# A change to a kernel

A Trainium2 kernel in raw Bass. Each change is traced through the code before it is run; then its result is given, and at the end why.

## The inputs

From the reference program:

~~~python
kernel_name = 'mk_prb_d1_jaxref_r4_9d404d'
_drawn_inputs = setup_inputs
def setup_inputs(seed: int=0):
    np.random.seed(seed)
    _w = jnp.asarray
    def _L0_attn_setup():
        import jax, jax.numpy as jnp
        import numpy as np
        B, S, HID = (1, 512, 1024)
        NH, NKV = (32, 8)
        HD = HID // NH
        GROUPS = NH // NKV
        ROPE_THETA = 10000.0
        def _rope_cos_sin(seq_len, head_dim, dtype=jnp.float32):
            inv_freq = 1.0 / ROPE_THETA ** (jnp.arange(0, head_dim, 2, dtype=jnp.float32) / head_dim)
            t = jnp.arange(seq_len, dtype=jnp.float32)
            freqs = jnp.outer(t, inv_freq)
            emb = jnp.concatenate([freqs, freqs], axis=-1)
            return (jnp.cos(emb).astype(dtype), jnp.sin(emb).astype(dtype))
        def _rotate_half(x):
            x1, x2 = jnp.split(x, 2, axis=-1)
            return jnp.concatenate([-x2, x1], axis=-1)
        def _apply_rope(x, cos, sin):
            return x * cos[None, None] + _rotate_half(x) * sin[None, None]
        key = jax.random.key(seed)
        k1, k2, k3, k4, k5 = jax.random.split(key, 5)
        return {'hidden_states': jax.random.normal(k1, (B, S, HID), jnp.float32), 'Wq': jax.random.normal(k2, (NH * HD, HID), jnp.float32) * 0.02, 'Wk': jax.random.normal(k3, (NKV * HD, HID), jnp.float32) * 0.02, 'Wv': jax.random.normal(k4, (NKV * HD, HID), jnp.float32) * 0.02, 'Wo': jax.random.normal(k5, (HID, NH * HD), jnp.float32) * 0.02}
    _L0_attn_in = _L0_attn_setup()
    def _L0_ffn_setup():
        import jax, jax.numpy as jnp
        import numpy as np
        B, S, D, O, E, R = (2, 1024, 1024, 1024, 8, 16)
        TOP_K = 2
        SCALING = 32.0 / 16.0
        key = jax.random.key(seed)
        k = jax.random.split(key, 6)
        x = jax.random.normal(k[0], (B, S, D), dtype=jnp.float32)
        W_base = jax.random.normal(k[1], (O, D), dtype=jnp.float32) * 0.02
        b_base = jax.random.normal(k[2], (O,), dtype=jnp.float32) * 0.02
        W_router = jax.random.normal(k[3], (E, D), dtype=jnp.float32) * 0.01
        lora_A = jax.random.normal(k[4], (E, R, D), dtype=jnp.float32) * (1.0 / np.sqrt(D))
        lora_B = jax.random.normal(k[5], (E, O, R), dtype=jnp.float32) * 0.02
        return {'x': x, 'W_base': W_base, 'b_base': b_base, 'W_router': W_router, 'lora_A': lora_A, 'lora_B': lora_B}
    _L0_ffn_in = _L0_ffn_setup()
    _d = {'L0_attn_hidden_states': _L0_attn_in['hidden_states'], 'L0_attn_Wq': _L0_attn_in['Wq'], 'L0_attn_Wk': _L0_attn_in['Wk'], 'L0_attn_Wv': _L0_attn_in['Wv'], 'L0_attn_Wo': _L0_attn_in['Wo'], 'L0_ffn_W_base': _L0_ffn_in['W_base'], 'L0_ffn_b_base': _L0_ffn_in['b_base'], 'L0_ffn_W_router': _L0_ffn_in['W_router'], 'L0_ffn_lora_A': _L0_ffn_in['lora_A'], 'L0_ffn_lora_B': _L0_ffn_in['lora_B']}
    _x0 = _d['L0_attn_hidden_states']
    _d['L0_attn_hidden_states'] = jax.random.normal(jax.random.fold_in(jax.random.key(seed), 1), (2, 2048, 1024), dtype=_x0.dtype)
    del _x0
    return _d
def setup_inputs(seed=0):
    import zlib
    import numpy as np
    out = dict(_drawn_inputs(seed))
    spreads = {}
    factors = {'L0_attn_Wq': 5.396, 'L0_attn_Wk': 4.622, 'L0_ffn_b_base': 3.438}
    for name, (base, spread) in spreads.items():
        noise = np.random.default_rng([zlib.crc32(name.encode()), seed]).standard_normal(out[name].shape)
        drawn = base * np.exp(spread * noise) if base else spread * noise
        out[name] = jnp.asarray(drawn.astype(out[name].dtype))
    for name, factor in factors.items():
        out[name] = (out[name] * factor).astype(out[name].dtype)
    return out
~~~

## The kernel

This version passes the check below. Parts that the changes do not touch are left out, as marked.

~~~python
from contextlib import ExitStack
import concourse.bass as bass
from concourse import mybir
F32 = mybir.dt.float32
F32R = mybir.dt.float32r
BF16 = mybir.dt.bfloat16
U32 = mybir.dt.uint32
ALU = mybir.AluOpType
ACT = mybir.ActivationFunctionType
AX = mybir.AxisListType
P = 128
BATCH, SEQ, HID = 2, 2048, 1024
NH, NKV, HD = 32, 8, 32
GQ = NH // NKV
# ... lines 15 to 21 left out
BANK = 512
QKH = NH + NKV
FT = QKH * HD // P
GROUPS = BATCH * NKV
CH = SEQ // BANK
KTILES = SEQ // P
PER = BANK // P
# ... lines 29 to 31 left out
MROW = 3 * HD
KROWS = MROW + 2
ADW = EXPERTS * RANK
ARW = ADW + EXPERTS
REST = 3 * P
FIRST = HID - 2 * REST
# ... lines 38 to 40 left out
    def sb(self, name, shape, dtype):
        return self.ctx.enter_context(self.nc.sbuf_tensor(f"{self.tag}_{name}", shape, dtype))
# ... lines 43 to 63 left out
def project_qkv(nc, x, wq, wk, wv, rope, ident_d, q_s, k_s, v_s):
    with ExitStack() as ctx:
        s = Scope(nc, ctx, "p1")
        NAT = 4
# ... lines 68 to 119 left out
        BANKS = QKVW // BANK
        heads_in = [(c * BANK // HD, min((c + 1) * BANK // HD, QKH)) for c in range(BANKS)]
        w_ps = [tp[:], qkv[:, 0:KT * P], ft[:, 0:KT * P]]
        WPS = len(w_ps)
        block = ctx.enter_context(nc.Block())
        @block.sync
        def _(sp):
# ... lines 127 to 131 left out
            for n, (w, r, _) in enumerate(weights):
# ... lines 133 to 179 left out
        def _(act):
            for n, (_, _, col) in enumerate(weights):
# ... lines 182 to 209 left out
        def _(pe):
            pe.wait_ge(consts_in, 16)
            for n in range(NW):
# ... lines 213 to 216 left out
                for k in range(KT):
                    mm = pe.transpose(w_ps[n % WPS][:, k * P:(k + 1) * P], w_nat[:, n % NAT, k * P:(k + 1) * P], ident[:])
                mm.then_inc(w_tp, 1)
            def turn_x(n, u):
# ... lines 221 to 227 left out
                for k in range(KT):
                    mm = pe.transpose(tp[:, k * P:(k + 1) * P], x_t[:, u, k * P:(k + 1) * P], ident[:])
                mm.then_inc(tp_ok, 1)
            def products(n, u, c):
# ... lines 232 to 239 left out
                for k in range(KT):
                    mm = three_passes(pe, qkv[:, cols], xt_hi[:, u, k, :], xt_lo[:, u, k, :],
                                      w_hi[:, k, cols], w_lo[:, k, cols], k == 0, k == KT - 1)
                mm.then_inc(mm_ok, 1)
            def turn_f(n):
# ... lines 245 to 248 left out
                for f in range(FT):
                    mm = pe.transpose(ft[:, f * P:(f + 1) * P], rot[:, f * P:(f + 1) * P], ident[:])
                mm.then_inc(ft_ok, 1)
            turn_x(0, 0)
            def tile(n, u):
                products(n, u, 0)
                if not before(n, 1):
                    turn_f(n - 1)
                products(n, u, 1)
                if not (isinstance(n, int) and n == TILES - 1):
                    turn_x(n + 1, 1 - u)
                products(n, u, 2)
            by_pairs(pe, TILES, tile)
            turn_f(TILES - 1)
        @block.vector
        def _(dve):
            def split_weights(n):
                col = weights[n][2]
                dve.wait_ge(w_hi_ok, n + 1)
                dve.tensor_tensor(w_lo[:, :, col:col + P], w_ps[n % WPS].rearrange("p (k c) -> p k c", k=KT),
                                  w_hi[:, :, col:col + P].bitcast(F32), ALU.subtract).then_inc(w_lo_ok, 1)
            def normalise(n, u):
                dve.wait_ge(x_in[u], 8 * (n - u) + 16)
                for c in range(HID // BANK):
                    dve.bn_stats(bn[:, u, c, :], x_t[:, u, c * BANK:(c + 1) * BANK]).then_inc(bn_ok, 1)
                wait_alone(dve, bn_ok, 2 * n + 2, waited)
                dve.bn_aggr(mean_var[:, u, :], bn[:, u].rearrange("p c s -> p (c s)")).then_inc(agg_ok, 1)
                dve.wait_ge(agg_ok, n + 1)
                dve.wait_ge(rstd_ok, n + 1)
                dve.tensor_scalar(x_t[:, u, :], x_t[:, u, :], mean_var[:, u, 0:1], rstd[:, u:u + 1],
                                  ALU.subtract, ALU.mult).then_inc(xn_ok, 1)
            def x_lo(n, u):
                dve.wait_ge(xh_ok, n + 1)
                dve.tensor_tensor(xt_lo[:, u].rearrange("p k c -> p (k c)"), tp[:],
                                  xt_hi[:, u].rearrange("p k c -> p (k c)").bitcast(F32),
                                  ALU.subtract).then_inc(xl_ok, 1)
            def rotary(n, u, c):
                h0, h1 = heads_in[c]
                dve.wait_ge(mm_ok, BANKS * n + c + 1)
                if c == 0 and not before(n, 1):
                    dve.wait_ge(rot_ok, n)
                q = qkv[:, h0 * HD:h1 * HD].rearrange("p (h d) -> p h d", d=HD)
                table = rope_t[:, bass.ds(n, 1), :]
                wide = lambda a, b: table[:, :, a:b].broadcast_to([P, h1 - h0, b - a])
                dve.tensor_tensor(by_cos[:, h0:h1, :], q, wide(0, HD), ALU.mult)
                dve.tensor_tensor(by_sin[:, h0:h1, 0:HALF], q[:, :, HALF:HD], wide(HD, HD + HALF), ALU.mult)
                dve.tensor_tensor(by_sin[:, h0:h1, HALF:HD], q[:, :, 0:HALF], wide(HD + HALF, 2 * HD),
                                  ALU.mult).then_inc(cs_ok, 1)
            def f_lo_sub(n):
                dve.wait_ge(fh_ok, n + 1)
                dve.tensor_tensor(f_lo[:].rearrange("p f c -> p (f c)"), ft[:, 0:FT * P],
                                  f_hi[:].rearrange("p f c -> p (f c)").bitcast(F32), ALU.subtract).then_inc(fl_ok, 1)
            for n in range(NW):
                if n == NW - 2:
                    normalise(0, 0)
                split_weights(n)
            x_lo(0, 0)
            dve.wait_ge(rope_in, 16)
            def tile(n, u):
                if not (isinstance(n, int) and n == TILES - 1):
                    normalise(n + 1, 1 - u)
                rotary(n, u, 0)
                if not before(n, 1):
                    f_lo_sub(n - 1)
                rotary(n, u, 1)
                if not (isinstance(n, int) and n == TILES - 1):
                    x_lo(n + 1, 1 - u)
                rotary(n, u, 2)
            by_pairs(dve, TILES, tile)
# ... lines 318 to 335 stand in the diff
LAST = [STEPS.index((c, PER * (c + 1) - 1)) for c in range(CH)]
BANKS = [(t, bank) for t, (c, j) in enumerate(STEPS) for bank in step_banks(c, j)]
NB = len(BANKS)
ENDS = [max(b for b in range(NB) if BANKS[b][0] == t) for t in range(NS)]
STARTS = [min(b for b in range(NB) if BANKS[b][0] == t) for t in range(NS)]
RING = 3
AHEAD = 3
NP = 8
CHAIN = 6
def max_order():
    uses, due = [], []
    for i in range(KTILES):
        for bank in max_banks(i):
            uses.append(bank)
            if due and due[0][0] == len(uses):
                uses.append(("turn", due.pop(0)[1]))
        if i % PER == PER - 1:
            due.append((len(uses) + CHAIN, i // PER))
    return uses + [("turn", c) for _, c in due]
ORDER = max_order()
N_USES = len(ORDER)
N_PIECES = sum(use[0] != "turn" for use in ORDER)
assert N_USES % RING == 0
def count(kind, n):
    return sum((use[0] == "turn") == (kind == "turn") for use in ORDER[:n])
def piece_done(i):
    return 1 + max(count("piece", n) for n, use in enumerate(ORDER) if use[0] != "turn" and use[1] == i)
def take_after(i):
    end = 1 + max(n for n, use in enumerate(ORDER) if use[0] != "turn" and use[1] == i)
# ... lines 365 to 388 stand in the diff
    for c in range(CH):
        for j in range(0, PER * (c + 1), PER):
            t = STEPS.index((c, j))
            if c == CH - 1 and j == PER * c:
                for k in range(PER):
                    summed.setdefault(t + k, []).append(t + k)
                continue
            pool_adds = PER - 1 if c < CH - 1 or j == PER * c else PER - 2
            for k in range(1, 1 + pool_adds):
                added[t + k] = t
            if pool_adds < PER - 1:
                summed.setdefault(t + PER + 1, []).append(t + PER - 1)
            summed.setdefault(t + PER + 2, []).append(t)
    return added, summed
ADDED, SUMMED = sum_schedule()
ADDS = sorted(ADDED)
SUMS = [x for t in sorted(SUMMED) for x in SUMMED[t]]
EVENTS = [e for t in range(NS) for e in [("weigh", t)] + [("sum", x) for x in SUMMED.get(t, [])]]
NE = len(EVENTS)
CHUNK_SUMS = [[x for x in SUMS if STEPS[x][0] == c] for c in range(CH)]
NORM_AT = [next(t for t in range(NS) if CHUNK_SUMS[c][-1] in SUMMED.get(t, [])) + 1 for c in range(CH - 1)]
HALVES_AT = [t + 2 for t in NORM_AT]
LOADS = 7
def weighed(t):
    return EVENTS.index(("weigh", t)) + 1
def summed(t):
    return EVENTS.index(("sum", t)) + 1
def left(t):
    taken = [weighed(t)]
    if t in SUMS:
        taken.append(summed(t))
    if t in ADDED:
        taken.append(summed(ADDED[t]))
    return max(taken)
def wait_after_start(eng, sem, value):
    if not (isinstance(value, int) and value <= 0):
        eng.wait_ge(sem, value)
def attention(nc, q_s, k_s, v_s, ident_d, mask_d, o_s):
    with ExitStack() as ctx:
        s = Scope(nc, ctx, "p2")
        ident = s.sb("ident", [P, P], F32)
        identb = s.sb("identb", [P, P], BF16)
        masks_f = s.sb("masks_f", [P, 2, P], F32)
        masks = s.sb("masks", [P, 2, GQ, P], BF16)
        ones = s.sb("ones", [P, HD], F32)
        q_st = [s.sb(f"q_st{u}", [P, GQ, SEQ], F32R) for u in range(2)]
# ... lines 435 to 441 stand in the diff
        o_raw = s.sb("o_raw", [P, 2, BANK], F32)
        sum_t = s.sb("sum_t", [P, BANK], F32)
        recip_t = s.sb("recip_t", [P, BANK // HD], F32)
        o_n = s.sb("o_n", [P, 2, BANK], F32)
        o_hi = s.sb("o_hi", [P, 2, BANK], F32R)
        o_lo = s.sb("o_lo", [P, 2, BANK], F32R)
        st = s.ps("st", [P, RING, BANK])
        sm = s.ps("sm", [P, RING, BANK])
        o_ps = s.ps("o", [P, BANK])
        sum_ps = s.ps("sum", [P, BANK])
        consts_in = s.sem("consts_in")
        waited = s.sem("waited")
        set_ok = s.sem("set_ok")
        cast_ok = s.sem("cast_ok")
        loaded = [[s.sem(f"loaded{u}{c}") for c in range(CH)] for u in range(2)]
        sm_ok = s.sem("sm_ok")
        piece_used = s.sem("piece_used")
        turn_used = s.sem("turn_used")
        stage_ok = s.sem("stage_ok")
        m_hi_ok = s.sem("m_hi_ok")
        m_in = [s.sem("m_in0"), s.sem("m_in1")]
        st_ok = s.sem("st_ok")
        p_ok = s.sem("p_ok")
        v_ok = s.sem("v_ok")
        add_ok = s.sem("add_ok")
        o_left = s.sem("o_left")
        sum_t_ok = s.sem("sum_t_ok")
        recip_ok = s.sem("recip_ok")
        norm_ok = s.sem("norm_ok")
        oh_ok = s.sem("oh_ok")
        ol_ok = s.sem("ol_ok")
        o_out = [s.sem("o_out0"), s.sem("o_out1")]
        def by_groups(eng, body):
            for g in range(GROUPS):
                body(g, g % 2)
        def is_first(g):
            return isinstance(g, int) and g == 0
# ... lines 479 to 487 stand in the diff
            return None if is_last(g) else (g + 1, 1 - u, b + AHEAD - NB)
        block = ctx.enter_context(nc.Block())
        @block.sync
        def _(sp):
            sp.dma_start(ident[:], ident_d).then_inc(consts_in, 16)
            sp.dma_start(masks_f[:], mask_d).then_inc(consts_in, 16)
            def load(g, u):
                batch, kv = g // NKV, g % NKV
                for c in range(CH):
                    cols = slice(c * BANK, (c + 1) * BANK)
                    toks = bass.ds(batch * SEQ + c * BANK, BANK)
                    for row, half in ((0, 0), (HD, 0), (2 * HD, 1)):
                        src = q_s[half, bass.ds(kv * P, P), toks].rearrange("(h d) t -> d h t", d=HD)
                        sp.dma_start(q_st[u][row:row + HD, :, cols].bitcast(F32), src).then_inc(loaded[u][c], 16)
                    for row, half in ((0, 0), (HD, 1), (2 * HD, 0)):
                        sp.dma_start(k_st[u][row:row + HD, cols].bitcast(F32),
                                     k_s[half, bass.ds(kv * HD, HD), toks]).then_inc(loaded[u][c], 16)
                    sp.dma_start(v_st[u][:, c * PER:(c + 1) * PER, :],
                                 v_s[toks, bass.ds(kv * HD, HD)].rearrange("(j p) d -> p j d", p=P)
                                 ).then_inc(loaded[u][c], 16)
            def turned(g, u, n, use):
                if use[0] != "turn":
                    return
                c = use[1]
                cols = slice(c * BANK, (c + 1) * BANK)
                wait_alone(sp, turn_used, CH * g + c + 1, waited)
                for row, m in ((MROW, m_hi), (MROW + 1, m_lo)):
                    sp.dma_start(q_st[u][row:row + 1, :, cols].bitcast(F32),
                                 m[:, c % 2, :].bitcast(F32)).then_inc(m_in[c % 2], 16)
            def store(g, c):
                batch, kv = g // NKV, g % NKV
                toks = bass.ds(batch * SEQ + c * BANK, BANK)
                for half, o, ready in ((0, o_hi, oh_ok), (1, o_lo, ol_ok)):
                    wait_alone(sp, ready, CH * g + c + 1, waited)
# ... lines 522 to 529 stand in the diff
                        wait_alone(sp, v_ok, NE * g, waited)
                    load(g + 1, 1 - u)
                for b, (t, _) in enumerate(BANKS):
                    for use in uses_at(g, u, b):
                        turned(*use)
                    if b == ENDS[2] and not is_first(g):
                        store(g - 1, CH - 1)
                    if b == ENDS[t] and t - 2 in HALVES_AT:
                        store(g, HALVES_AT.index(t - 2))
            by_groups(sp, body)
            store(GROUPS - 1, CH - 1)
            for k in range(2):
                sp.wait_ge(o_out[k], 32 * (GROUPS * CH // 2))
        @block.gpsimd
        def _(pool):
            pool.memset(ones[:], 1.0).then_inc(set_ok, 1)
            pool.wait_ge(set_ok, 1)
            pool.memset(stage[:], 0.0).then_inc(set_ok, 1)
            for u in range(2):
                pool.wait_ge(set_ok, 2 + u)
                pool.memset(k_st[u][MROW:KROWS, :].bitcast(F32), 1.0).then_inc(set_ok, 1)
            def halves(g, c):
                n = CH * g + c
                wait_alone(pool, norm_ok, n + 1, waited)
                wait_after_start(pool, o_out[c % 2], 32 * (CH // 2 * g + c // 2))
                pool.tensor_copy(o_hi[:, c % 2, :], o_n[:, c % 2, :]).then_inc(oh_ok, 1)
                pool.wait_ge(oh_ok, n + 1)
                pool.tensor_tensor(o_lo[:, c % 2, :], o_n[:, c % 2, :], o_hi[:, c % 2, :].bitcast(F32),
                                   ALU.subtract).then_inc(ol_ok, 1)
            def body(g, u):
                for t in range(NS):
                    if t in ADDED:
                        base, q0 = ADDED[t], q_from(t)
                        total = probs[:, base % NP, :, q0:BANK]
                        wait_alone(pool, p_ok, NB * g + ENDS[t] + 1, waited)
                        if t == base + 1:
                            pool.wait_ge(v_ok, NE * g + weighed(base))
                        else:
                            pool.wait_ge(add_ok, len(ADDS) * g + ADDS.index(t))
                        pool.tensor_tensor(total, total, probs[:, t % NP, :, q0:BANK], ALU.add).then_inc(add_ok, 1)
                    if t == 2 and not is_first(g):
                        halves(g - 1, CH - 1)
                    if t in HALVES_AT:
                        halves(g, HALVES_AT.index(t))
            by_groups(pool, body)
            halves(GROUPS - 1, CH - 1)
        @block.scalar
        def _(act):
            def turned(g, u, n, use):
                if use[0] != "turn":
                    return
                c = use[1]
                wait_after_start(act, m_in[c % 2], 32 * (CH // 2 * g + c // 2))
                act.wait_ge(sm_ok, N_USES * g + n + 1)
                act.activation(m_hi[:, c % 2, :], sm[0:GQ, n % RING, :], ACT.Copy).then_inc(m_hi_ok, 1)
# ... lines 585 to 598 stand in the diff
                    wait_after_start(act, v_ok, old)
                act.activation(out, src, ACT.Exp, scale=SM_SCALE).then_inc(p_ok, 1)
            def take_o(g, c):
                n = CH * g + c
# ... lines 603 to 610 stand in the diff
                for b, (t, _) in enumerate(BANKS):
                    for use in uses_at(g, u, b):
                        turned(*use)
                    if ahead := bank_ahead(g, u, b):
                        exponential(*ahead)
                    if b == ENDS[t] and t in LAST:
                        take_o(g, LAST.index(t))
            by_groups(act, body)
        @block.tensor
        def _(pe):
            pe.wait_ge(consts_in, 32)
            pe.wait_ge(set_ok, 4)
            pe.wait_ge(cast_ok, 2)
            def use_bank(g, u, n, use):
                at = n % RING
                if n >= RING:
                    kind, before_g = ORDER[n - RING][0], g
                else:
                    kind, before_g = ORDER[n - RING + N_USES][0], g - 1
                taken = (n - RING) % N_USES + 1
                if kind == "turn":
                    wait_after_start(pe, turn_used, CH * before_g + count("turn", taken))
                else:
                    wait_after_start(pe, piece_used, N_PIECES * before_g + count("piece", taken))
                if use[0] == "turn":
                    c = use[1]
                    pe.wait_ge(stage_ok, KTILES * g + PER * (c + 1))
                    for k in range(PER):
                        slot = (PER * c + k) % (2 * PER)
                        mm = pe.transpose(sm[:, at, k * P:(k + 1) * P], stage[:, slot, :], ident[:])
                    mm.then_inc(sm_ok, 1)
                    return
                kind, i, h0, x = use
                if i % PER == 0 and n == ORDER.index(max_banks(i)[0]):
                    pe.wait_ge(loaded[u][i // PER], 8 * LOADS * (g - u) + 16 * LOADS)
                rows = slice(i * P, (i + 1) * P)
# ... lines 647 to 662 stand in the diff
                t, (kind, c, j, h0, per) = BANKS[b]
                at, q0 = b % RING, q_from(t)
                if j == 0 and b == STARTS[t]:
                    pe.wait_ge(m_in[c % 2], 32 * (CH // 2 * g + c // 2 + 1))
                taken = NB * g + b - RING + 1 if b >= RING else NB * (g - 1) + max(
                    x for x in range(NB) if x % RING == at) + 1
                wait_after_start(pe, p_ok, taken)
                keys = k_st[u][0:KROWS, j * P:(j + 1) * P]
# ... lines 671 to 687 stand in the diff
                q0 = q_from(t)
                for h in range(GQ):
                    mm = pe.matmul(out[h * HD:(h + 1) * HD, q0:BANK], sta, probs[:, t % NP, h, q0:BANK],
                                   start=first, stop=last)
                return mm
            def values(g, u, t):
                c, j = STEPS[t]
                pe.wait_ge(p_ok, NB * g + ENDS[t] + 1)
                if j == 0:
                    wait_after_start(pe, o_left, CH * g + c)
                weigh(t, o_ps, v_st[u][:, j, :], j == 0, t in LAST).then_inc(v_ok, 1)
            def sums(g, t):
                for x in SUMMED.get(t, []):
                    c = STEPS[x][0]
                    mine = CHUNK_SUMS[c]
                    if x == mine[0]:
                        wait_after_start(pe, norm_ok, CH * g + c)
                    into = [k for k, add in enumerate(ADDS) if ADDED[add] == x]
# ... lines 706 to 713 stand in the diff
                for b, (t, _) in enumerate(BANKS):
                    for use in uses_at(g, u, b):
                        use_bank(*use)
                    if ahead := bank_ahead(g, u, b):
                        logits(*ahead)
                    if b == ENDS[t]:
                        values(g, u, t)
                        sums(g, t)
            by_groups(pe, body)
        @block.vector
        def _(dve):
            dve.wait_ge(consts_in, 32)
            dve.tensor_copy(identb[:], ident[:]).then_inc(cast_ok, 1)
# ... lines 727 to 733 stand in the diff
            def take(g, u, n, use):
                if use[0] == "turn":
                    if n == N_USES - 1 and is_last(g):
# ... lines 737 to 752 stand in the diff
                    largest(g, LARGEST_AFTER[n])
                if n in LOW_AFTER:
                    if n > 0:
                        low(g, LOW_AFTER[n])
                    elif not is_first(g):
                        low(g - 1, LOW_AFTER[n])
            def low(g, n):
                c = ORDER[n][1]
                dve.wait_ge(m_hi_ok, CH * g + c + 1)
                dve.tensor_tensor(m_lo[:, c % 2, :], sm[0:GQ, n % RING, :], m_hi[:, c % 2, :].bitcast(F32),
                                  ALU.subtract).then_inc(turn_used, 1)
            def normalise(g, c):
                n = CH * g + c
                dve.wait_ge(v_ok, NE * g + summed(CHUNK_SUMS[c][-1]))
                dve.transpose(sum_t[:], sum_ps[:]).then_inc(sum_t_ok, 1)
                dve.wait_ge(sum_t_ok, n + 1)
                dve.reciprocal(recip_t[:], sum_t[:].rearrange("p (b k) -> p b k", k=HD)[:, :, 0]).then_inc(recip_ok, 1)
                dve.wait_ge(recip_ok, 2 * n + 1)
                dve.transpose(sum_ps[:].rearrange("p (b k) -> p b k", k=HD),
                              recip_t[:].unsqueeze(2).broadcast_to([P, BANK // HD, HD])).then_inc(recip_ok, 1)
                dve.wait_ge(recip_ok, 2 * n + 2)
# ... lines 774 to 781 stand in the diff
                        normalise(g - 1, CH - 1)
                    if b == STARTS[t] and t in NORM_AT:
                        normalise(g, NORM_AT.index(t))
                    for use in uses_at(g, u, b):
                        take(*use)
            by_groups(dve, body)
            normalise(GROUPS - 1, CH - 1)
def output(nc, x, wo, wb, bias, w_router, lora_a, lora_b, ident_d, iota_d, o_s, out):
    with ExitStack() as ctx:
        s = Scope(nc, ctx, "p3")
        ident = s.sb("ident", [P, P], F32)
        iota = s.sb("iota", [P, EXPERTS], F32)
        bias_t = s.sb("bias", [P, HID], F32)
        wo_hi = s.sb("wo_hi", [P, KT, HID], F32R)
        wo_lo = s.sb("wo_lo", [P, KT, HID], F32R)
        wb_hi = s.sb("wb_hi", [P, KT, HID + ARW], F32R)
        wb_lo = s.sb("wb_lo", [P, KT, HID + ARW], F32R)
        b_hi = s.sb("b_hi", [P, HID], F32R)
        b_lo = s.sb("b_lo", [P, HID], F32R)
        x_t = s.sb("x", [P, 2, HID], F32)
        res = s.sb("res", [P, 2, HID], F32)
        bn = s.sb("bn", [P, 2, HID // BANK, 6], F32)
        mean_var = s.sb("mean_var", [P, 2, 2], F32)
        var_eps = s.sb("var_eps", [P, 2], F32)
        rstd = s.sb("rstd", [P, 2], F32)
        minus_half = s.sb("minus_half", [P, 1], F32)
        xt_hi = s.sb("xt_hi", [P, 2, KT, P], F32R)
        xt_lo = s.sb("xt_lo", [P, 2, KT, P], F32R)
        o_hi = s.sb("o_hi", [P, 2, KT, P], F32R)
        o_lo = s.sb("o_lo", [P, 2, KT, P], F32R)
        ar = s.sb("ar", [P, ARW], F32)
        top = s.sb("top", [P, 8], F32)
        at = s.sb("at", [P, 8], U32)
        at_f = s.sb("at_f", [P, 2], F32)
        gap = s.sb("gap", [P, 1], F32)
        e_gap = s.sb("e_gap", [P, 1], F32)
        half_sum = s.sb("half_sum", [P, 1], F32)
        w_top = s.sb("w_top", [P, 2], F32)
        gate = s.sb("gate", [P, 2, EXPERTS], F32)
        gates = s.sb("gates", [P, EXPERTS], F32)
        hg = s.sb("hg", [P, ADW], F32)
        hgt_hi = s.sb("hgt_hi", [P, P], F32R)
        hgt_lo = s.sb("hgt_lo", [P, P], F32R)
        tp = s.ps("tp", [P, KT * P])
        acc = s.ps("acc", [P, 2, 3, BANK])
        consts_in = s.sem("consts_in")
        waited = s.sem("waited")
        nat = [x_t[:, 0, :], x_t[:, 1, :], res[:, 0, :]]
        b_nat = res[:, 1, :]
        NAT = len(nat)
        w_in = [s.sem(f"w_in{k}") for k in range(NAT)]
        b_in = s.sem("b_in")
        w_tp = s.sem("w_tp")
        w_hi_ok = s.sem("w_hi_ok")
        w_lo_ok = s.sem("w_lo_ok")
        x_in = [s.sem("x_in0"), s.sem("x_in1")]
        o_in = [s.sem("o_in0"), s.sem("o_in1")]
        bn_ok = s.sem("bn_ok")
        var_ok = s.sem("var_ok")
        eps_ok = s.sem("eps_ok")
        rstd_ok = s.sem("rstd_ok")
        res_ok = s.sem("res_ok")
        xn_ok = s.sem("xn_ok")
        tp_ok = s.sem("tp_ok")
        xh_ok = s.sem("xh_ok")
        xl_ok = s.sem("xl_ok")
# ... lines 848 to 862 left out
        for w, hi, lo in ((wo, wo_hi, wo_lo), (wb, wb_hi, wb_lo)):
            for r in range(KT):
                at_col = r * P + (ARW if w is wb and r * P >= FIRST else 0)
                weights.append((w[r * P:(r + 1) * P, :], P, hi[:, :, at_col:at_col + P], lo[:, :, at_col:at_col + P]))
        for w, rows, at_col in ((lora_a.rearrange("e r d -> (e r) d"), P, FIRST), (w_router, EXPERTS, FIRST + ADW)):
            weights.append((w, rows, wb_hi[:, :, at_col:at_col + rows], wb_lo[:, :, at_col:at_col + rows]))
        NW = len(weights)
        w_ps = [tp[:]] + [acc[:, u, 0:2, :].rearrange("p b c -> p (b c)") for u in range(2)]
        WPS = len(w_ps)
# ... lines 872 to 874 left out
        def _(sp):
# ... lines 876 to 878 left out
            for n, (w, rows, _, _) in enumerate(weights):
                if n >= NAT:
                    sp.wait_ge(w_tp, n - NAT + 1)
                sp.dma_start(nat[n % NAT][0:rows, :], w).then_inc(w_in[n % NAT], 16)
# ... lines 883 to 924 left out
        def _(act):
# ... lines 926 to 928 left out
            for n, (_, _, hi, _) in enumerate(weights):
# ... lines 930 to 952 left out
        def _(pe):
            pe.wait_ge(consts_in, 48)
            for n, (_, rows, hi, _) in enumerate(weights):
# ... lines 956 to 959 left out
                for k in range(KT):
                    mm = pe.transpose(w_ps[n % WPS][:, k * rows:(k + 1) * rows], nat[n % NAT][0:rows, k * P:(k + 1) * P],
                                      ident[0:rows, 0:rows])
                mm.then_inc(w_tp, 1)
# ... lines 964 to 966 left out
            for k in range(KT):
                mm = pe.transpose(tp[:, k * P:(k + 1) * P], b_nat[:, k * P:(k + 1) * P], ident[:])
            mm.then_inc(w_tp, 1)
            def turn_x(n, u):
# ... lines 971 to 979 left out
                for k in range(KT):
                    mm = pe.transpose(tp[:, k * P:(k + 1) * P], x_t[:, u, k * P:(k + 1) * P], ident[:])
                mm.then_inc(tp_ok, 1)
            def base_products(u, b):
                width = FIRST + ARW if b == 0 else REST
                col = 0 if b == 0 else columns[b].start + ARW
                for k in range(KT):
                    mm = three_passes(pe, acc[:, u, b, 0:width], xt_hi[:, u, k, :], xt_lo[:, u, k, :],
                                      wb_hi[:, k, col:col + width], wb_lo[:, k, col:col + width],
                                      k == 0, b == 0 and k == KT - 1)
                return mm
# ... lines 991 to 996 left out
            def tile(n, u):
# ... lines 998 to 1019 left out
                for b, cols in enumerate(columns):
                    mm = three_passes(pe, acc[:, u, b, 0:cols.stop - cols.start], hgt_hi[:], hgt_lo[:],
                                      b_hi[:, cols], b_lo[:, cols], False, True)
                mm.then_inc(acc_ok, 1)
            by_pairs(pe, TILES, tile)
        @block.vector
        def _(dve):
            dve.wait_ge(consts_in, 48)
            for n, (_, _, hi, lo) in enumerate(weights):
# ... lines 1029 to 1048 left out
            def route(n, u):
# ... lines 1050 to 1063 left out
                then(dve.max_index(out=at[:], in_max=top[:], in_values=logit))
                dve.tensor_copy(at_f[:], at[:, 0:2])
# ... lines 1066 to 1078 left out
                assert step == GATE_STEPS
            def finish(n, u):
                dve.wait_ge(acc_ok, n + 1)
                first = res[:, u, 0:FIRST]
                rest = res[:, u, FIRST:HID].rearrange("p (b c) -> p b c", c=REST)
                dve.tensor_tensor(first, acc[:, u, 0, 0:FIRST], first, ALU.add)
                dve.tensor_tensor(rest, acc[:, u, 1:3, 0:REST], rest, ALU.add).then_inc(out_ok, 1)
# ... lines 1086 to 1102 left out
def build(nc, ins, out):
    def scratch(name, shape):
        return nc.dram_tensor(name, shape, F32, kind="Internal").ap()
# ... lines 1106 to 1112 left out
    attention(nc, q_s, k_s, v_s, ins["ident"], ins["masks"], o_s)
# ... lines 1114 to 1116 left out
def constants():
# ... lines 1118 to 1124 left out
    return {
        "rope": np.ascontiguousarray(np.tile(row, (BATCH, 1)).reshape(TILES, P, 2 * HD).transpose(1, 0, 2)),
        "ident": np.eye(P, dtype=np.float32),
        "masks": np.stack([hidden, hidden.T], axis=1).astype(np.float32),
        "iota": np.tile(np.arange(EXPERTS, dtype=np.float32), (P, 1)),
    }
def kernel(**inputs):
# ... lines 1132 to 1136 left out
    for name, value in {**inputs, **constants()}.items():
        a = np.ascontiguousarray(value)
        arrays[f"in_{name}"] = a
        ins[name] = nc.dram_tensor(f"in_{name}", a.shape, mybir.dt.from_np(a.dtype), kind="ExternalInput").ap()
    out = nc.dram_tensor("out_dram", (BATCH, SEQ, HID), F32, kind="ExternalOutput").ap()
# ... lines 1142 to 1144 left out
~~~

## The check

Each version is built for the chip and then run in the instruction-level simulator with its race detector on. The run must end, and the outputs must be finite and agree with the reference within bounds. A version can fail by a data race, a semaphore race, a deadlock, NaN or inf, wrong values, a read of memory that it has not written, or a refusal by the build. The simulator fills memory that was never written with NaN and refuses most reads of bytes that still belong to an earlier tile. The race detector takes semaphore waits and drains, with what follows from them, as order. Queue order serves between TensorE's matmuls and transposes, except in the row-tile case below; on another engine it does not order a compute instruction's write after an earlier compute instruction's read, whatever the distance. It also counts as data races, when nothing orders them, two engines on one PSUM bank and 32-partition quadrant, reads included; two matmuls from different row tiles of one tiling mode into one bank and quadrant; and two Pool instructions in which different Q7 cores both read or both write the same 16 partitions, the cores being counted from each operand's start partition. A wait on an engine's compute instruction covers its earlier compute instructions. Most reads of SBUF or PSUM bytes last written under another tensor's name are refused, padding included.

## Change 1, to the kernel above

~~~diff
--- before.py
+++ after.py
@@ -318,18 +318,14 @@
             f_lo_sub(TILES - 1)
 def max_banks(i):
     banks = [("whole", i, h, c) for c in range(i // PER) for h in range(GQ)]
-    rest = i % PER
-    per = {0: 0, 1: GQ, 2: 2, 3: 1}[rest]
-    if per:
-        banks += [("rest", i, h, per) for h in range(0, GQ, per)]
-    return banks + [("diagonal", i, 0, GQ)]
+    per = PER // (i % PER + 1)
+    return banks + [("part", i, h, per) for h in range(0, GQ, per)]
 def step_banks(c, j):
     a = j - PER * c
     if a < 0:
         return [("whole", c, j, h, 1) for h in range(GQ)]
-    per = {0: 1, 1: 2, 2: GQ}.get(a)
-    banks = [("rest", c, j, h, per) for h in range(0, GQ, per)] if per else []
-    return banks + [("diagonal", c, j, 0, GQ)]
+    per = PER // (PER - a)
+    return [("part", c, j, h, per) for h in range(0, GQ, per)]
 STEPS = [(c, j) for c in range(CH) for j in range(PER * (c + 1))]
 NS = len(STEPS)
 FIRST_STEP = [STEPS.index((c, 0)) for c in range(CH)]
@@ -365,24 +361,36 @@
     return min(n for n in range(end, N_USES) if ORDER[n][0] != "turn") if i < KTILES - 1 else end - 1
 LARGEST_AFTER = {take_after(i): i for i in range(KTILES)}
 LOW_AFTER = {(n + 1) % N_USES: n for n, use in enumerate(ORDER) if use[0] == "turn"}
-LEAD, TURN_GAP, PIECE_FIXED = 0.58, 0.02, 145
+TURN_GAP, PIECE_FIXED = 0.02, 145
+SLACK, LEAD, LEAD_GROWS = 0.05, 0.56, 0.06
 def q_from(t):
     c, j = STEPS[t]
     return max(0, j - PER * c) * P
 def max_schedule():
-    wide = [{"turn": 0, "rest": use[1] % PER * P * use[-1]}.get(use[0], BANK) for use in ORDER]
-    cost = [w + PIECE_FIXED if w else 0 for w in wide]
+    wide = [(use[1] % PER + 1) * P * use[-1] if use[0] == "part" else BANK for use in ORDER]
+    cost = [0 if use[0] == "turn" else w + PIECE_FIXED for w, use in zip(wide, ORDER)]
     cost[-1] = TURN_GAP * sum(cost)
-    at = [(sum(cost[:n]) + (n == N_USES - 1) * cost[n]) / sum(cost) - LEAD for n in range(N_USES)]
+    at = [(sum(cost[:n]) + (n == N_USES - 1) * cost[n]) / sum(cost) for n in range(N_USES)]
     other = [BANK + (b in ENDS) * 2 * (BANK - q_from(t)) for b, (t, _) in enumerate(BANKS)]
     done = [sum(other[:b]) / sum(other) for b in range(NB)]
-    table = {}
-    for nxt in (0, 1):
-        for n, use in enumerate(ORDER):
-            if 0 <= at[n] + nxt < 1:
-                b = max(x for x in range(NB) if done[x] <= at[n] + nxt)
-                table.setdefault(b, []).append((nxt, n, use))
-    return table, sum(x < 0 for x in at)
+    knots = [(done[STARTS[FIRST_STEP[c]]], at[ORDER.index(("turn", c))] + SLACK) for c in range(CH)]
+    lead = knots[-1][1] - knots[-1][0]
+    def reached(x):
+        if x >= knots[-1][0]:
+            return x + max(lead, min(LEAD, lead + LEAD_GROWS * (x - knots[-1][0])))
+        c = max(c for c in range(CH) if knots[c][0] <= x)
+        (x0, y0), (x1, y1) = knots[c:c + 2]
+        return y0 + (y1 - y0) * (x - x0) / (x1 - x0)
+    wanted = [(g, n) for g in range(GROUPS) for n in range(N_USES)]
+    head, table, k = [], {}, 0
+    for g in range(GROUPS):
+        for b in range(NB):
+            while k < len(wanted) and wanted[k][0] + at[wanted[k][1]] <= reached(g + done[b]):
+                mine = head if g == 0 and b == 0 else table.setdefault((g, b), [])
+                mine.append(wanted[k])
+                k += 1
+    assert k == len(wanted)
+    return table, head
 USES, HEAD = max_schedule()
 def sum_schedule():
     added, summed = {}, {}
@@ -435,7 +443,7 @@
         k_st = [s.sb(f"k_st{u}", [P, SEQ], F32R) for u in range(2)]
         v_st = [s.sb(f"v_st{u}", [P, KTILES, HD], F32) for u in range(2)]
         probs = s.sb("probs", [P, NP, GQ, BANK], F32)
-        mx = s.sb("mx", [P, PER, GQ, CH + 1], F32)
+        mx = s.sb("mx", [P, PER, GQ, CH], F32)
         stage = s.sb("stage", [P, 2 * PER, P], F32)
         m_hi = s.sb("m_hi", [GQ, 2, BANK], F32R)
         m_lo = s.sb("m_lo", [GQ, 2, BANK], F32R)
@@ -479,9 +487,8 @@
         def is_last(g):
             return isinstance(g, int) and g == GROUPS - 1
         def uses_at(g, u, b):
-            for nxt, n, use in USES.get(b, []):
-                if not (nxt and is_last(g)):
-                    yield g + nxt, (u + nxt) % 2, n, use
+            for to, n in USES.get((g, b), []):
+                yield to, to % 2, n, ORDER[n]
         def bank_ahead(g, u, b):
             if b + AHEAD < NB:
                 return g, u, b + AHEAD
@@ -522,8 +529,8 @@
                     sp.dma_start(o_s[half, bass.ds(kv * P, P), toks],
                                  o[:, c % 2, :].bitcast(F32)).then_inc(o_out[c % 2], 16)
             load(0, 0)
-            for n, use in enumerate(ORDER[:HEAD]):
-                turned(0, 0, n, use)
+            for g, n in HEAD:
+                turned(g, g % 2, n, ORDER[n])
             def body(g, u):
                 if not is_last(g):
                     if not is_first(g):
@@ -585,14 +592,8 @@
             def exponential(g, u, b):
                 t, (kind, c, j, h, per) = BANKS[b]
                 q0 = q_from(t)
-                if kind == "diagonal":
-                    out = probs[:, t % NP, :, q0:q0 + P]
-                    src = st[:, b % RING, :].rearrange("p (h q) -> p h q", h=GQ)
-                elif kind == "rest":
-                    out = probs[:, t % NP, h:h + per, q0 + P:BANK]
-                    src = st[:, b % RING, 0:per * (BANK - q0 - P)].rearrange("p (h q) -> p h q", h=per)
-                else:
-                    out, src = probs[:, t % NP, h, :], st[:, b % RING, :]
+                out = probs[:, t % NP, h:h + per, q0:BANK]
+                src = st[:, b % RING, 0:per * (BANK - q0)].rearrange("p (h q) -> p h q", h=per)
                 act.wait_ge(st_ok, NB * g + b + 1)
                 if b == STARTS[t]:
                     old = NE * g + left(t - NP) if t >= NP else NE * (g - 1) + left(t - NP + NS)
@@ -603,8 +604,8 @@
                 wait_after_start(act, norm_ok, n - 1)
                 act.wait_ge(v_ok, NE * g + weighed(LAST[c]))
                 act.activation(o_raw[:, c % 2, :], o_ps[:], ACT.Copy).then_inc(o_left, 1)
-            for n, use in enumerate(ORDER[:HEAD]):
-                turned(0, 0, n, use)
+            for g, n in HEAD:
+                turned(g, g % 2, n, ORDER[n])
             for b in range(AHEAD):
                 exponential(0, 0, b)
             def body(g, u):
@@ -647,16 +648,13 @@
                 if kind == "whole":
                     mm = pe.matmul(sm[:, at, :], q_st[u][0:MROW, h0, rows], k_st[u][0:MROW, x * BANK:(x + 1) * BANK],
                                    start=True, stop=True)
-                elif kind == "rest":
-                    w, k0 = i % PER * P, i // PER * BANK
-                    for k in range(x):
-                        mm = pe.matmul(sm[:, at, k * w:(k + 1) * w], q_st[u][0:MROW, h0 + k, rows],
-                                       k_st[u][0:MROW, k0:k0 + w], start=True, stop=True)
                 else:
-                    for h in range(GQ):
-                        pe.matmul(sm[:, at, h * P:(h + 1) * P], q_st[u][0:MROW, h, rows], k_st[u][0:MROW, rows],
+                    k0, k1 = i // PER * BANK, (i + 1) * P
+                    part = sm[:, at, 0:x * (k1 - k0)].rearrange("p (h k) -> p h k", h=x)
+                    for h in range(x):
+                        pe.matmul(part[:, h, :], q_st[u][0:MROW, h0 + h, rows], k_st[u][0:MROW, k0:k1],
                                   start=h == 0, stop=False, skip_group_check=True)
-                    mm = pe.matmul(sm[:, at, :], identb[:], masks[:, 0].rearrange("p h k -> p (h k)"),
+                    mm = pe.matmul(part[:, :, k1 - k0 - P:k1 - k0], identb[:], masks[:, 0, 0:x, :],
                                    start=False, stop=True, skip_group_check=True)
                 mm.then_inc(sm_ok, 1)
             def logits(g, u, b):
@@ -671,17 +669,11 @@
                 if kind == "whole":
                     mm = pe.matmul(st[:, at, :], keys, q_st[u][0:KROWS, h0, c * BANK:(c + 1) * BANK],
                                    start=True, stop=True)
-                elif kind == "rest":
-                    w = BANK - q0 - P
-                    for k in range(per):
-                        mm = pe.matmul(st[:, at, k * w:(k + 1) * w], keys,
-                                       q_st[u][0:KROWS, h0 + k, c * BANK + q0 + P:(c + 1) * BANK],
-                                       start=True, stop=True)
                 else:
-                    for h in range(GQ):
-                        pe.matmul(st[:, at, h * P:(h + 1) * P], keys, q_st[u][0:KROWS, h, j * P:(j + 1) * P],
-                                  start=h == 0, stop=False, skip_group_check=True)
-                    mm = pe.matmul(st[:, at, :], identb[:], masks[:, 1].rearrange("p h q -> p (h q)"),
+                    part = st[:, at, 0:per * (BANK - q0)].rearrange("p (h q) -> p h q", h=per)
+                    pe.matmul(part, keys, q_st[u][0:KROWS, h0:h0 + per, c * BANK + q0:(c + 1) * BANK],
+                              start=True, stop=False, skip_group_check=True)
+                    mm = pe.matmul(part[:, :, 0:P], identb[:], masks[:, 1, 0:per, :],
                                    start=False, stop=True, skip_group_check=True)
                 mm.then_inc(st_ok, 1)
             def weigh(t, out, sta, first, last):
@@ -706,8 +698,8 @@
                     if into:
                         pe.wait_ge(add_ok, len(ADDS) * g + into[-1] + 1)
                     weigh(x, sum_ps, ones[:], x == mine[0], x == mine[-1]).then_inc(v_ok, 1)
-            for n, use in enumerate(ORDER[:HEAD]):
-                use_bank(0, 0, n, use)
+            for g, n in HEAD:
+                use_bank(g, g % 2, n, ORDER[n])
             for b in range(AHEAD):
                 logits(0, 0, b)
             def body(g, u):
@@ -727,7 +719,7 @@
             dve.tensor_copy(masks[:], masks_f[:].unsqueeze(2).broadcast_to([P, 2, GQ, P])).then_inc(cast_ok, 1)
             dve.wait_ge(set_ok, 4)
             def largest(g, i):
-                slots = i // PER + (i % PER > 0) + 1
+                slots = i // PER + 1
                 dve.wait_ge(piece_used, N_PIECES * g + piece_done(i))
                 dve.tensor_reduce(stage[:, i % (2 * PER), 0:GQ], mx[:, i % PER, :, 0:slots], AX.X, ALU.max,
                                   negate=True).then_inc(stage_ok, 1)
@@ -737,16 +729,11 @@
                         low(g, n)
                     return
                 kind, i, h, x = use
-                src, slot = sm[:, n % RING, :], i // PER
                 if kind == "whole":
-                    out = mx[:, i % PER, h, x:x + 1]
-                elif kind == "rest":
-                    src = sm[:, n % RING, 0:x * (i % PER) * P].rearrange("p (h k) -> p h k", h=x)
-                    out = mx[:, i % PER, h:h + x, slot:slot + 1]
+                    src, out = sm[:, n % RING, :], mx[:, i % PER, h, x:x + 1]
                 else:
-                    src = src.rearrange("p (h k) -> p h k", h=GQ)
-                    slot += i % PER > 0
-                    out = mx[:, i % PER, :, slot:slot + 1]
+                    src = sm[:, n % RING, 0:x * (i % PER + 1) * P].rearrange("p (h k) -> p h k", h=x)
+                    out = mx[:, i % PER, h:h + x, i // PER:i // PER + 1]
                 dve.wait_ge(sm_ok, N_USES * g + n + 1)
                 dve.tensor_reduce(out, src, AX.X, ALU.max).then_inc(piece_used, 1)
                 if n in LARGEST_AFTER:
@@ -774,8 +761,8 @@
                 dve.wait_ge(o_left, n + 1)
                 wait_after_start(dve, ol_ok, n - 1)
                 dve.tensor_tensor(o_n[:, c % 2, :], o_raw[:, c % 2, :], sum_ps[:], ALU.mult).then_inc(norm_ok, 1)
-            for n, use in enumerate(ORDER[:HEAD]):
-                take(0, 0, n, use)
+            for g, n in HEAD:
+                take(g, g % 2, n, ORDER[n])
             def body(g, u):
                 for b, (t, _) in enumerate(BANKS):
                     if b == STARTS[t] and t == 1 and not is_first(g):
~~~

### Trace

1. The hunks, in order.
   - `max_banks`, `step_banks`: "rest" plus "diagonal" pieces become "part" pieces. This touches the `sm` and `st` bank contents and ORDER/BANKS.
   - `max_schedule`: new costs, knots, a table keyed `(g, b)`, and HEAD as a list.
   - `mx` shrinks from CH + 1 to CH slots.
   - `uses_at` and the four HEAD loops (SP, ACT, PE, DVE) take `(g, n)` pairs.
   - `exponential`: one source and destination form over `probs` and `st`.
   - `use_bank`, `logits`: joint matmuls, with the mask added on part of the bank.
   - `largest`, `take`: slots of `mx`.

2. Counts. `per = PER // (i % PER + 1)` gives 4, 2, 1, 1, so 1, 2, 4, 4 banks, 11 per chunk. The old code gave 1, 2, 3, 5, also 11. Pieces: 11 + 27 + 43 + 59 = 140. With four turns N_USES = 144, and `assert N_USES % RING == 0` holds. `PER // (PER - a)` gives 1, 1, 2, 4, so 4, 4, 2, 1 banks; NB = 140 again. Slot reuse across groups goes by `x % RING == at`, which needs no multiple of 3.

3. Does every piece fit a bank? Max widths are 128·4, 256·2, 384, 512. Logit widths are 512, 384, 256·2, 128·4. All are at most 512 fp32, one 2 KiB bank.

4. Are the accumulate bits right? In `use_bank` only h = 0 has `start=True`; the other heads write disjoint columns of the same bank and all 128 partitions. The Trainium skill's PSUM page says such a first matmul clears the bank's bits and later ones overwrite where the bit is clear. The mask matmul then meets set bits and adds on `k1 - k0 - P:k1 - k0`, the diagonal block. In `logits` one start matmul covers `part`, and the mask adds on `0:P`, the queries of tile j. Both are sound.

5. Is `mx` covered? "whole" writes slots x < i // PER and "part" writes slot i // PER for all heads. `slots = i // PER + 1` reads exactly those, at most 4 = CH. Can a write for i + 4 overtake `largest(i)`? It waits on `sm_ok` for use n, whose PE use waited on `piece_used` of n - 3, a DVE instruction after `largest(i)`, since at least six pieces lie between. That wait covers it.

6. `exponential` reads `0:per * (BANK - q0)` and writes `h:h + per, q0:BANK`. The pieces of a step cover all four heads, and `values` waits for `ENDS[t]`. No unwritten column is read.

7. ORDER by hand. Lengths after i = 0..3 are 1, 3, 7, 11, so `due` = (17, 0). i = 4 brings 16, and the first piece of i = 5 makes 17, so turn 0 has index 17. After i = 5, 6, 7 the lengths are 23, 31, 39, so `due` = (45, 1). The sixth piece of i = 8 makes 45, so turn 1 has index 45. Its low part, by `LOW_AFTER`, comes after use 46.

8. Costs. A piece is 512 + 145 = 657, or 384 + 145 = 529 for i % 4 = 2 parts. There are 124 and 16 of these: 81468 + 8464 = 89932. The last turn adds 2 %, so the sum is 91730.6.
   - `at[17]`: 13·657 + 4·529 = 10657, giving 0.11618.
   - `at[45]`: 36·657 + 8·529 = 27884, giving 0.30398.
   - `at[44]`: 27227, giving 0.29682.

9. `other`. 140·512 = 71680. The ends add 28·1024 + 4·(768 + 512 + 256) = 34816, so the total is 106496. Chunk 0 has banks 0 to 10, ENDS 3, 7, 9, 10. Banks 0 to 7 sum to 4096 + 1024 + 768 = 5888. Banks 8, 9, 10 add 512, 1024, 768, so `STARTS[FIRST_STEP[1]]` = 11 stands at 8192, done 0.07692.

10. HEAD. `reached(0)` = 0.11618 + 0.05 = 0.16618. Uses 17 and 18 are in HEAD (a turn costs 0, so `at[18]` = `at[17]`). Thus turn 0 and its `low` are issued before `logits(0, 0, 0)`, whose `m_in[0]` wait of 32 is met.

11. Is turn 1 issued before PE waits for it? PE runs `uses_at(g, u, b)`, then `logits(*ahead)` with b + 3. The first bank of chunk 1 is 11, so its logits are issued in the body at b = 8, after the uses of b = 8. The second knot puts reach 0.35398 at bank 11, but what counts is bank 8. `reached(done[8])` = 0.16618 + 0.18780·(5888/8192) = 0.16618 + 0.13498 = 0.30116. This admits use 44 (0.29682) and not use 45 (0.30398). The drop over three banks is 0.18780·(2304/8192) = 0.05282, more than SLACK = 0.05. Turn 1 therefore falls into table entry (0, 9).

12. Following it on PE at g = 0, b = 8: `logits(0, 0, 11)` has t with STEPS (1, 0), j == 0 and b == STARTS[t]. It executes `pe.wait_ge(m_in[c % 2], 32 * (CH // 2 * g + c // 2 + 1))`, i.e. `m_in[1]` ≥ 32. The only increments of `m_in[1]` are in SP `turned`, after `wait_alone(sp, turn_used, CH * g + c + 1, waited)`, i.e. `turn_used` ≥ 2. Only `low` increments `turn_used`; the second needs `m_hi_ok` ≥ 2, from ACT after `sm_ok` ≥ 46. `sm_ok` 46 comes from PE's transposes for use 45, which stand behind the blocked wait in PE's own queue.

13. Could another engine break the cycle? HEAD ended near 0.166, and chunk 1 appears in no earlier entry. DMA and ACT supply neither count. The cycle PE → SP → DVE → ACT → PE is closed. Bank 8 of group 0 is reached on any timing, and its earlier waits (`p_ok`, `loaded`, `piece_used`) come from work already issued.

14. The other knots. For chunk 2, the slope 0.3024/0.1923 times 0.02163 is 0.034, below 0.05. For chunk 3, 1.279·0.02163 = 0.028. Both are reached in time. Later groups lead by at least 0.473, and by at most 0.56, so uses stay within g + 1 and the two buffers of `q_st` and `k_st` suffice.

15. Weighing. Operand shapes, accumulation, `mx` slots and ring waits close. The schedule leaves turn 1 of group 0 one body index too late, by 0.0028 of the cost scale, and the wait in `logits` then can never be met. This is certain on every schedule, and no earlier race was found in the printed lines. The forecast is a deadlock in the attention block.

Verdict before the run: it deadlocks (chance of passing: 4 in 100).

### Result

The version deadlocked.

~~~text
DeadlockException: Deadlock detected!
simulate(): machine quiescent with 29 timeline(s) still parked — deadlock:
  core 0 I-10214: parked on SemWait { wait: SyncWait { sync_type: semaphore, id: 149, ant_name: Some("p2_m_in1"), wait_mode: sem_ge_imm, wait_value: Some(32), wait_reg: None }, receive_overhead_ns: 12 }
  core 0 I-1563: parked on SemWait { wait: SyncWait { sync_type: semaphore, id: 145, ant_name: Some("p2_turn_used"), wait_mode: sem_ge_imm, wait_value: Some(2), wait_reg: None }, receive_overhead_ns: 0 }
  core 0 I-25847: parked on SemWait { wait: SyncWait { sync_type: semaphore, id: 143, ant_name: Some("p2_sm_ok"), wait_mode: sem_ge_imm, wait_value: Some(47), wait_reg: None }, receive_overhead_ns: 7 }
[cut]
~~~

## Trying a fix

Steps 11 and 12 found it. PE's `logits` wait is the message's `p2_m_in1` 32; SP's is `turn_used` 2; `sm_ok` 47 is DVE's wait for use 46. The message is cut. The `knots` line must aim `AHEAD` banks earlier, for every chunk.

~~~diff
--- before.py
+++ after.py
@@ -374,5 +374,5 @@
     other = [BANK + (b in ENDS) * 2 * (BANK - q_from(t)) for b, (t, _) in enumerate(BANKS)]
     done = [sum(other[:b]) / sum(other) for b in range(NB)]
-    knots = [(done[STARTS[FIRST_STEP[c]]], at[ORDER.index(("turn", c))] + SLACK) for c in range(CH)]
+    knots = [(done[max(0, STARTS[FIRST_STEP[c]] - AHEAD)], at[ORDER.index(("turn", c))] + SLACK) for c in range(CH)]
     lead = knots[-1][1] - knots[-1][0]
     def reached(x):
~~~

At b = 8 the reach becomes 0.35398, above 0.30398, so uses 45 and 46 precede the wait; bank 7 already admits them. Chunks 2 and 3 gain the same margin, and `max` keeps chunk 0 at bank 0. The initial lead rises from 0.473 to 0.495, still under `LEAD`, so two buffers serve. ORDER and ring waits stay. The remaining risk is a second fault the deadlock hid, in the joint matmuls or left-out lines; passing is likely. Chance of passing: 86 in 100.

The patched version passed the check.

The pass confirms that the moved knots end the deadlock; no chip run was made. It is a cure: PE gets turn 1 ahead of its wait. "must aim `AHEAD` banks earlier, for every chunk" is too strong: `max` leaves chunk 0 at bank 0, and step 14 finds chunks 2 and 3 in time. What it gives up is some lateness: until the lead reaches `LEAD`, maxima are issued earlier. `SLACK` was not tested alone.

## Why change 1 failed

The deciding rule comes from the code: an engine's queue must not meet a wait before its own instructions on which the release depends. Before the change, every use with a position below `LEAD` = 0.58 stood in HEAD, turn 1 among them, ahead of all logits. The Trainium skill's page on debugging hangs lists an unsatisfiable set of semaphore waits as a hang cause, so a chip would hang too (not run).

The trace in hindsight. The forecast was right, and by the real cause. Steps 11 and 12 decided it.

Step 13 is false in two places. "DMA and ACT supply neither count": the DMAs in `turned` increment `m_in[1]`, and ACT increments `m_hi_ok`, as step 12 says. "chunk 1 appears in no earlier entry": pieces of i = 4 to 7 do appear earlier, and only the turn of chunk 1 does not.

The failing run settles that group 0 hangs at that knot. The slack that step 14 finds for chunks 2 and 3 was never reached in it, and the patched version, which passed, moved those knots too.

To carry over. When a generated issue schedule is re-timed, compute the body index of each use on which an awaited result depends, here turn 1 and use 46, after which its `low` comes. Compare it with the index at which the same queue waits for that result, which a look-ahead puts before the index of the bank that uses it.
